# A change to a kernel

A Trainium2 kernel in raw Bass. Each change is traced through the code before it is run; then its result is given, and at the end why.

## The inputs

From the reference program:

~~~python
kernel_name = 'mk_adaln_attn_ffn_d1_seqx_r8_74b6df'
~~~

The reference program's inputs, by name, type and shape:

~~~text
x: float32 [8, 128, 512]
itok_B_14_62: int32 [8]
itok_B_3_7: int32 [8]
L0_cond_W: float32 [512, 512]
L0_cond_b: float32 [512]
L0_cond_lora_A: float32 [64, 512, 16]
L0_cond_lora_B: float32 [64, 512, 16]
L0_attn_Wq: float32 [512, 512]
L0_attn_Wkv: float32 [512, 256]
L0_attn_Wo: float32 [512, 512]
L0_attn_bo: float32 [512]
L0_cond2_A: float32 [8, 512, 16]
L0_cond2_B: float32 [8, 16, 512]
L0_ffn_A: float32 [64, 16, 512]
L0_ffn_B: float32 [64, 512, 16]
L0_ffn_Wr: float32 [64, 512]
~~~

## The kernel

This version passes the check below. Parts that the changes do not touch are left out, as marked.

~~~python
from contextlib import ExitStack
import concourse.bass as bass
from concourse import mybir
F32 = mybir.dt.float32
BF16 = mybir.dt.bfloat16
I32 = mybir.dt.int32
ALU = mybir.AluOpType
ACT = mybir.ActivationFunctionType
AX_X = mybir.AxisListType.X
P = 128
def adaln_attn_ffn_kernel(nc, x, cond_ids, cond2_ids, W, b, lora_A, lora_B, Wq, Wkv, Wo, bo,
                          cond2_A, cond2_B, ffn_A, ffn_B, Wr, out):
    NBATCH, T, D = x.shape
    NPAIR = NBATCH // 2
    R = lora_A.shape[2]
    NLORA, NCOND2 = lora_A.shape[0], cond2_A.shape[0]
    KV = Wkv.shape[1]
    H, G, HD = 32, 8, 16
    REP = H // G
    C = D // P
    K, RF, _ = ffn_A.shape
    NI = K * RF // P
    NH = K * RF
    TOP8 = 2
    SCALE = float(HD) ** -0.5
    LORA_SCALE, FFN_SCALE = 2.0, 2.0
    FAR = -3.0e38
    assert T == P and NBATCH * R == P and G * HD == P and C == REP == 4 and 2 * K == P
    with ExitStack() as ctx:
        def sb(name, shape, dt=F32):
            return ctx.enter_context(nc.sbuf_tensor(name, shape, dt))
        def sem(name):
            return ctx.enter_context(nc.semaphore(name))
        def sems(name):
            return [sem(f"{name}{s}") for s in range(2)]
        ident = sb("ident", [P, P])
        identb = sb("identb", [P, P], BF16)
        causal = sb("causal", [P, 4, P], BF16)
        own = sb("own", [P, NBATCH])
        own2 = sb("own2", [P, NBATCH])
        maxsel = sb("maxsel", [P, G, P], BF16)
        onespad = sb("onespad", [P, 2, 32])
        w_sb = sb("w_sb", [P, C, D])
        wq_sb = sb("wq_sb", [P, C, D])
# ... lines 45 to 50 left out
        la_sb = sb("la_sb", [P, C, NBATCH * R])
        lb_sb = sb("lb_sb", [P, C, NBATCH * R])
        ca_sb = sb("ca_sb", [P, C, NBATCH * R])
        cb_sb = sb("cb_sb", [P, D])
        fa_sb = sb("fa_sb", [P, NI, D])
# ... lines 56 to 58 left out
        wf = sb("wf", [P, C + 2, D + KV])
        bq = sb("bq", [P, REP])
        bkv_bc = wf[:, C + 1, D:D + KV]
        cbT = sb("cbT", [P, C, P])
        woT = sb("woT", [P, C, REP, P])
        wob = sb("wob", [P, REP, P])
        bz = sb("bz", [P, 1])
        faT = sb("faT", [P, C, NH + K])
        mm = sb("mm", [P, NH + K])
        fb_sb = sb("fb_sb", [P, NI, D])
        xs = [sb(f"xs{s}", [P, D]) for s in range(2)]
        xr = [sb(f"xr{s}", [P, D]) for s in range(2)]
        xT = sb("xT", [P, C, 2, P])
        uT = sb("uT", [P, 2, P])
        qT_all = fa_sb[:, :, :].rearrange("p n (r t) -> p n r t", r=REP)
        kn = woT[:, 0:2].rearrange("p a r n -> p (a r n)").rearrange("p (g j d) -> p g j d", g=G, j=G)
        vn = woT[:, 2:4].rearrange("p a r n -> p (a r n)").rearrange("p (g j d) -> p g j d", g=G, j=G)
        zx = wkv_sb[:, :, :].rearrange("p c n -> p (c n)").rearrange("p (n t) -> p n t", n=NBATCH)
        kT_all = sb("kT_all", [P, G, P])
        kTm = [sb(f"kTm{s}", [P, G, P]) for s in range(2)]
        vpad = [sb(f"vpad{s}", [P, G, 32]) for s in range(2)]
        qT = [sb(f"qT{s}", [P, REP, P]) for s in range(2)]
        mx = [sb(f"mx{s}", [P, REP, G]) for s in range(2)]
        mhl = [sb(f"mhl{s}", [P, REP, G, 2], BF16) for s in range(2)]
        mT = [sb(f"mT{s}", [P, 4 * P], BF16) for s in range(2)]
        PT = [PT_fb[:, s * G * 4 * P:(s + 1) * G * 4 * P].rearrange("p (g n) -> p g n", g=G) for s in range(2)]
        rden = sb("rden", [P, 4 * P])
        ctxT = sb("ctxT", [P, REP, 2, P])
        zT = [sb(f"zT{s}", [P, P]) for s in range(2)]
        rs = [sb(f"rs{s}", [P, K]) for s in range(2)]
        rest = [sb(f"rest{s}", [P, K]) for s in range(2)]
        top = [sb(f"top{s}", [P, 8 * TOP8]) for s in range(2)]
# ... lines 91 to 94 left out
        faT_flat = faT[:, :, :].rearrange("p c n -> p (c n)")
        hG = [faT_flat[:, s * NH:(s + 1) * NH] for s in range(2)]
        hGT = [faT_flat[:, (2 + s) * NH:(3 + s) * NH].rearrange("p (i t) -> p i t", i=NI) for s in range(2)]
        fin = [sb(f"fin{s}", [P, D]) for s in range(2)]
        X = [ctx.enter_context(nc.psum_tensor(f"X{s}", [P, 1024], F32)) for s in range(2)]
        CX = [ctx.enter_context(nc.psum_tensor(f"CX{s}", [P, 512], F32)) for s in range(2)]
        DN = [ctx.enter_context(nc.psum_tensor(f"DN{s}", [P, 512], F32)) for s in range(2)]
        bank = [X[0][:, 0:512], X[0][:, 512:1024], X[1][:, 0:512], X[1][:, 512:1024],
                CX[0][:, :], CX[1][:, :], DN[0][:, :], DN[1][:, :]]
        NB = len(bank)
        consts = sem("consts")
        pool_step = sem("pool_step")
        zeroed = sem("zeroed")
# ... lines 108 to 116 left out
        fb_ready = sem("fb_ready")
        pre_ps = sem("pre_ps")
        pre_out = [sem("pre_dve"), sem("pre_act")]
        x_in = sems("x_in")
        xr_in = sems("xr_in")
        xT_ps, xT_ready = sem("xT_ps"), sem("xT_ready")
        u_ps, u_ready = sem("u_ps"), sem("u_ready")
        kv_ps, kv_ready, zx_ps, zx_ready = sem("kv_ps"), sem("kv_ready"), sem("zx_ps"), sem("zx_ready")
        kT_ps, kT_ready, operands = sem("kT_ps"), sem("kT_ready"), sems("operands")
        q_ps, q_ready = sem("q_ps"), sem("q_ready")
        s_ps, max_ready, mhi_ready, m_ready = sems("s_ps"), sems("max_ready"), sems("mhi_ready"), sems("m_ready")
        mT_ps, mT_ready = sems("mT_ps"), sems("mT_ready")
        st_ps, exp_ready, pm_ready = sems("st_ps"), sems("exp_ready"), sems("pm_ready")
# ... lines 130 to 133 left out
        hG_ready, hGT_ps, hGT_ready = sems("hG_ready"), sems("hGT_ps"), sems("hGT_ready")
        o_ps, xb_ready, fin_ready, stored = sems("o_ps"), sems("xb_ready"), sems("fin_ready"), sems("stored")
        fold = [("fold", c, part) for c in range(C + 2) for part in ("q", "kv")]
        jobs = fold + [("bias_cols", 0, ""), ("cbT", 0, "")]
        jobs += [("woT", r, "") for r in range(REP)] + [("faT", i, "") for i in range(NI)] + [("wrT", 0, "")]
        jobs += [("wob", 0, ""), ("bz", 0, "")] + [("mm", n, "") for n in range(3)]
        at = {job[:2] if job[0] != "fold" else job: j for j, job in enumerate(jobs)}
        def job_io(job):
            kind, n, part = job
            o = bank[at[job if kind == "fold" else job[:2]] % NB]
            if kind == "fold" and part == "q":
                return (o.rearrange("p (g r d) -> p r g d", g=G, r=REP),
                        wf[:, n, 0:D].rearrange("p (r g d) -> p r g d", r=REP, g=G))
            if kind == "fold":
                return (o[:, 0:KV].rearrange("p (g t d) -> p t g d", g=G, t=2),
                        wf[:, n, D:D + KV].rearrange("p (t g d) -> p t g d", t=2, g=G))
            if kind == "bias_cols":
                return o[:, 0:REP], bq[:, :]
            if kind == "cbT":
                return o.rearrange("p (c n) -> p c n", c=C), cbT[:, :, :]
            if kind == "woT":
                return o.rearrange("p (c n) -> p c n", c=C), woT[:, :, n, :]
            if kind == "faT":
                return o.rearrange("p (c n) -> p c n", c=C), faT[:, :, n * P:(n + 1) * P]
            if kind == "wrT":
                return o[:, 0:C * K].rearrange("p (c n) -> p c n", c=C), faT[:, :, NH:NH + K]
            if kind == "wob":
                return o.rearrange("p (r n) -> p r n", r=REP), wob[:, :, :]
            if kind == "bz":
                return o[:, 0:1], bz[:, :]
            lo, hi = 512 * n, min(512 * n + 512, NH + K)
            return o[:, 0:hi - lo], mm[:, lo:hi]
        def wait_jobs(eng, n):
            eng.wait_ge(pre_out[0], (n + 1) // 2)
            eng.wait_ge(pre_out[1], n // 2)
        block = ctx.enter_context(nc.Block())
        @block.sync
        def _(sp):
            sp.dma_start(ids[:, 0, :], cond_ids.rearrange("(a n) -> a n", a=1)).then_inc(ids_in, 16)
            sp.dma_start(ids[:, 1, :], cond2_ids.rearrange("(a n) -> a n", a=1)).then_inc(ids_in, 16)
            sp.dma_start(w_sb[:, :, :], W.rearrange("(p c) n -> p c n", c=C)).then_inc(w_in, 16)
            for s in range(2):
                sp.dma_start(xs[s][:, :], x[s]).then_inc(x_in[s], 16)
            sp.wait_ge(ids_in, 32)
            with sp.Fori(0, NBATCH) as n:
                a = sp.value_load(ids[0:1, 0, bass.ds(n, 1)], min_val=0, max_val=NLORA - 1)
                sp.dma_start(lb_sb[:, :, bass.ds(R * n, R)], lora_B[bass.ds(a, 1)].rearrange(
                    "a (p c) r -> p (a c) r", c=C)).then_inc(lora_in, 16)
                sp.dma_start(la_sb[:, :, bass.ds(R * n, R)], lora_A[bass.ds(a, 1)].rearrange(
                    "a (p c) r -> p (a c) r", c=C)).then_inc(lora_in, 16)
            sp.dma_start(wr_sb[:, :], Wr).then_inc(fa_in, 16)
            for c2 in range(2):
                sp.dma_start(fa_sb[K * c2:K * (c2 + 1), :, :],
                             ffn_A.rearrange("k (i c) n -> c k i n", c=2)[c2]).then_inc(fa_in, 16)
            fbv = ffn_B.rearrange("k n r -> k (n r)")
            sp.dma_start(fb_raw[0:K, :], fbv).then_inc(fb_in, 16)
            sp.dma_start(fb_raw[K:2 * K, 0:D * RF - 1], fbv[:, 1:D * RF]).then_inc(fb_in, 16)
            with sp.Fori(0, NPAIR - 1) as i:
                sp.wait_ge(xT_ps, 2 * i + 2)
                for s in range(2):
                    sp.dma_start(xs[s][:, :], x[bass.ds(2 * i + 2 + s, 1)].rearrange("a t n -> (a t) n"))\
                      .then_inc(x_in[s], 16)
            for s in range(2):
                sp.dma_start(xr[s][:, :], x[s]).then_inc(xr_in[s], 16)
            def store(i, s):
                sp.wait_ge(fin_ready[s], i + 1)
                sp.dma_start(out[bass.ds(2 * i + s, 1)].rearrange("a t n -> (a t) n"), fin[s][:, :])\
                  .then_inc(stored[s], 16)
            with sp.Fori(0, NPAIR - 1) as i:
                for s in range(2):
                    store(i, s)
                    sp.dma_start(xr[s][:, :], x[bass.ds(2 * i + 2 + s, 1)].rearrange("a t n -> (a t) n"))\
                      .then_inc(xr_in[s], 16)
            for s in range(2):
                store(NPAIR - 1, s)
            for s in range(2):
                sp.wait_ge(stored[s], 16 * NPAIR)
        @block.gpsimd
        def _(pool):
            steps = [0]
            def then_wait(ins):
                steps[0] += 1
                ins.then_inc(pool_step, 1)
                pool.wait_ge(pool_step, steps[0])
            def band(t, low, high, pattern):
                then_wait(pool.memset(t, 1.0))
                then_wait(pool.affine_select(out=t, in_=t, compare_op=ALU.is_ge, fill=0.0, base=-low,
                                             pattern=[[-a, n] for a, n in pattern], channel_multiplier=1))
                then_wait(pool.affine_select(out=t, in_=t, compare_op=ALU.is_ge, fill=0.0, base=high,
                                             pattern=[[a, n] for a, n in pattern], channel_multiplier=-1))
# ... lines 224 to 227 left out
            then_wait(pool.memset(causal[:, :, :], 0.0))
            then_wait(pool.affine_select(out=causal[:, :, :], in_=causal[:, :, :], compare_op=ALU.is_ge,
                                         fill=FAR, base=0, pattern=[[0, 4], [-1, P]], channel_multiplier=1))
            band(maxsel[:, :, :], 0, 1, [(2, G), (0, P)])
            pool.memset(onespad[:, :, :], 0.0).then_inc(pool_step, 1)
            pool.wait_ge(pool_step, steps[0] + 1)
            pool.memset(onespad[:, 0, 0:HD], 1.0)
# ... lines 235 to 248 left out
            last.then_inc(fb_ready, 1)
            def prepare(i):
                for s in range(2):
                    n = bass.ds(2 * i + s, 1)
                    pool.tensor_tensor(kTm[s][:, :, :], kT_all[:, n, :].broadcast_to([P, G, P]),
                                       own[:, :].unsqueeze(2).broadcast_to([P, G, P]), ALU.mult)
                    pool.tensor_copy(qT[s][:, :, :], qT_all[:, n, :, :].rearrange("p n r t -> p (n r) t"))
                    v = vn[:, n, :, :].rearrange("p n (l e) d -> p (n l) e d", e=2)
                    o = vpad[s][:, :, :].rearrange("p (l e) d -> p l e d", e=2)
                    pool.tensor_copy(o[:, :, 0, 0:HD], v[:, :, 0, :])
                    pool.tensor_copy(o[:, :, 1, HD:2 * HD], v[:, :, 1, :]).then_inc(operands[s], 1)
            def masks(i):
                for u in range(4):
                    for s in range(2):
                        pool.wait_ge(exp_ready[s], 4 * i + u + 1)
                        pool.sem_inc(pool_passed, 1)
                        pt = PT[s][:, 2 * u:2 * u + 2, :].rearrange("p g (r q) -> p (g r) q", q=P)
                        pool.affine_select(out=pt, in_=pt, compare_op=ALU.is_ge, fill=0.0, base=0,
                                           pattern=[[0, 2 * REP], [1, P]], channel_multiplier=-1)\
                            .then_inc(pm_ready[s], 1)
            def residual(i):
                for s in range(2):
                    pool.wait_ge(xr_in[s], 16 * i + 16)
                    pool.tensor_tensor(xr[s][:, :], xr[s][:, :], bo_bc[:, :], ALU.add).then_inc(xb_ready[s], 1)
            pool.wait_ge(zeroed, 1)
            pool.wait_ge(bias_in, 48)
            pool.wait_ge(q_ready, NPAIR)
            pool.wait_ge(kv_ready, NPAIR)
            pool.wait_ge(kT_ready, 1)
            prepare(0)
            with pool.Fori(0, NPAIR - 1) as i:
                residual(i)
# ... lines 281 to 286 left out
        def _(act):
# ... lines 288 to 292 left out
            for g in range(G):
                act.dma_start(wo_sb[HD * g:HD * (g + 1), :, :],
                              Wo.rearrange("(g r d) n -> g d r n", g=G, r=REP)[g]).then_inc(wo_in, 16)
            for j, job in enumerate(jobs):
                if j % 2:
                    act.wait_ge(pre_ps, j + 1)
                    src, dst = job_io(job)
                    act.activation(dst, src, ACT.Copy).then_inc(pre_out[1], 1)
            act.wait_ge(pre_ps, len(jobs))
            act.wait_ge(pre_out[0], (len(jobs) + 1) // 2)
            act.wait_ge(pre_out[1], len(jobs) // 2)
            act.wait_ge(fb_ready, 1)
            with act.Fori(0, NPAIR) as i:
                for s in range(2):
                    act.wait_ge(xT_ps, 2 * i + s + 1)
                    act.activation(xT[:, :, s, :], X[s][:, 0:512].rearrange("p (c t) -> p c t", c=C), ACT.Copy)\
                       .then_inc(xT_ready, 1)
                act.wait_ge(q_ps, i + 1)
                for r in range(REP):
                    last = act.activation(qT_all[:, bass.ds(2 * i, 2), r, :], X[0][:, 2 * r * P:2 * (r + 1) * P]
                                          .rearrange("p (s t) -> p s t", s=2), ACT.Identity, bias=bq[:, r:r + 1])
                last.then_inc(q_ready, 1)
            act.wait_ge(kT_ps, 1)
            act.activation(kT_all[:, :, :], X[0][:, :].rearrange("p (g t) -> p g t", g=G), ACT.Copy).then_inc(kT_ready, 1)
            with act.Fori(0, NPAIR) as i:
                for u in range(4):
                    for s in range(2):
# ... lines 320 to 330 left out
        def _(dve):
            for s in range(2):
                dve.memset(vpad[s][:, :, :], 0.0)
                last = dve.memset(mT[s][:, :], 0.0)
            last.then_inc(zeroed, 1)
            dve.wait_ge(zeroed, 1)
            for j, job in enumerate(jobs):
                if j % 2 == 0:
                    dve.wait_ge(pre_ps, j + 1)
                    src, dst = job_io(job)
                    dve.tensor_copy(dst, src).then_inc(pre_out[0], 1)
            wait_jobs(dve, len(jobs))
            dve.wait_ge(consts, 1)
            dstep = sem("dstep")
            CHAIN = 9
            with dve.Fori(0, NPAIR) as i:
                dve.wait_ge(u_ps, i + 1)
                for s in range(2):
                    last = dve.tensor_scalar(uT[:, s, :], DN[0][:, s * P:(s + 1) * P],
                                             own2[:, bass.ds(2 * i + s, 1)], None, ALU.mult)
                last.then_inc(u_ready, 1)
                dve.wait_ge(kv_ps, i + 1)
                for s in range(2):
                    for t, o in enumerate((kn, vn)):
                        last = dve.tensor_tensor(
# ... lines 356 to 363 left out
                                             own[:, bass.ds(2 * i + s, 1)], ALU.add, ALU.mult)
                last.then_inc(zx_ready, 1)
            dve.wait_ge(zx_ready, NPAIR)
            with dve.Fori(0, NPAIR) as i:
                for u in range(REP):
                    for s in range(2):
                        dve.wait_ge(s_ps[s], 4 * i + u + 1)
# ... lines 371 to 380 left out
                       .then_inc(m_ready[s], 1)
                for s in range(2):
                    dve.wait_ge(mT_ps[s], i + 1)
                    dve.tensor_copy(mT[s][0:2 * G, :], DN[s][0:2 * G, :]).then_inc(mT_ready[s], 1)
                for s in range(2):
                    dve.wait_ge(pv_ps[s], i + 1)
                    dve.reciprocal(rden[:, :], DN[s][:, :]).then_inc(rden_ready[s], 1)
# ... lines 388 to 391 left out
                    dve.wait_ge(ctx_ready[s], i + 1)
                dve.wait_ge(z_ps, i + 1)
                for s in range(2):
                    dve.scalar_tensor_tensor(out=zT[s][:, :], in0=DN[0][:, s * P:(s + 1) * P],
                                             scalar=own[:, bass.ds(2 * i + s, 1)],
                                             in1=zx[:, bass.ds(2 * i + s, 1), :].rearrange("p n t -> p (n t)"),
                                             op0=ALU.mult, op1=ALU.add).then_inc(z_ready[s], 1)
                def step(ins, s, n):
                    ins.then_inc(dstep, 1)
                    dve.wait_ge(dstep, 2 * CHAIN * i + CHAIN * s + n)
                    dve.sem_inc(dve_passed, 1)
# ... lines 403 to 425 left out
                    dve.tensor_tensor(fin[s][:, :], CX[s][:, :], xr[s][:, :], ALU.add).then_inc(fin_ready[s], 1)
        @block.tensor
        def _(pe):
            pe.wait_ge(consts, 1)
            pe.wait_ge(w_in, 48)
            for j, job in enumerate(jobs):
                kind, n, part = job
                o = bank[j % NB]
                if j >= NB:
                    pe.wait_ge(pre_out[j % 2], (j - NB) // 2 + 1)
                if kind == "fold":
                    if n == C and part == "q":
# ... lines 438 to 467 left out
                            last = pe.matmul(o[:, r * P:(r + 1) * P], woT[:, c, r, :], cbT[:, c, :],
                                             start=(c == 0), stop=(c == C - 1))
                elif kind == "bz":
                    for c in range(C):
                        last = pe.matmul(o[:, 0:1], cbT[:, c, :], bo_sb[:, c:c + 1], start=(c == 0), stop=(c == C - 1))
                else:
                    wait_jobs(pe, at[("wrT", 0)] + 1)
# ... lines 475 to 477 left out
                                         start=(c == 0), stop=(c == C - 1))
                last.then_inc(pre_ps, 1)
            wait_jobs(pe, len(jobs))
            pe.wait_ge(zeroed, 1)
            with pe.Fori(0, NPAIR) as i:
                for s in range(2):
                    pe.wait_ge(x_in[s], 16 * i + 16)
                    for c in range(C):
                        last = pe.transpose(X[s][:, c * P:(c + 1) * P], xs[s][:, c::C], ident[:, :])
                    last.then_inc(xT_ps, 1)
                pe.wait_ge(xT_ready, 2 * i + 2)
                for c in range(C):
                    last = pe.matmul(DN[0][:, 0:2 * P], la_sb[:, c, :], xT[:, c, :, :], start=(c == 0), stop=(c == C - 1))
                last.then_inc(u_ps, 1)
                for r in range(REP):
                    o = X[0][:, 2 * r * P:(2 * r + 2) * P]
                    for c in range(C):
                        pe.matmul(o, wf[:, c, r * P:(r + 1) * P], xT[:, c, :, :], start=(c == 0), stop=False)
                    if r == 0:
                        pe.wait_ge(u_ready, i + 1)
                    last = pe.matmul(o, wf[:, C, r * P:(r + 1) * P], uT[:, :, :], start=False, stop=True)
                last.then_inc(q_ps, 1)
                for s in range(2):
                    for c in range(C):
                        pe.matmul(CX[s][:, 0:KV], xT[:, c, s, :], wf[:, c, D:D + KV], start=(c == 0), stop=False)
                    last = pe.matmul(CX[s][:, 0:KV], uT[:, s, :], wf[:, C, D:D + KV], start=False, stop=True)
                last.then_inc(kv_ps, 1)
                for c in range(C):
                    last = pe.matmul(DN[1][:, 0:2 * P], cbT[:, c, :], xT[:, c, :, :], start=(c == 0), stop=(c == C - 1))
                last.then_inc(zx_ps, 1)
                pe.wait_ge(q_ready, i + 1)
            pe.wait_ge(kv_ready, NPAIR)
            for g in range(G):
                last = pe.transpose(X[0][:, g * P:(g + 1) * P], kn[:, g, :, :].rearrange("p j d -> p (j d)"), ident[:, :])
            last.then_inc(kT_ps, 1)
            pe.wait_ge(kT_ready, 1)
            with pe.Fori(0, NPAIR) as i:
                for u in range(REP):
                    for s in range(2):
                        if u == 0:
                            pe.wait_ge(operands[s], i + 1)
                        else:
                            pe.wait_ge(max_ready[s], 4 * i + u)
                        for half in range(2):
                            o = X[s][:, half * 512:(half + 1) * 512]
                            pe.matmul(o, identb[:, :], causal[:, :, :], start=True, stop=False)
                            last = pe.matmul(o, qT[s][:, u, :], kTm[s][:, 4 * half:4 * half + 4, :],
                                             start=False, stop=True)
                        last.then_inc(s_ps[s], 1)
                for s in range(2):
                    pe.wait_ge(m_ready[s], i + 1)
                    for r in range(REP):
                        last = pe.matmul(DN[s][0:2 * G, r * P:(r + 1) * P], mhl[s][:, r, :, :], identb[:, :],
                                         start=True, stop=True)
                    last.then_inc(mT_ps[s], 1)
                for u in range(4):
                    for s in range(2):
                        if u == 0:
                            pe.wait_ge(mT_ready[s], i + 1)
                        else:
                            pe.wait_ge(exp_ready[s], 4 * i + u)
                        for j in range(2):
                            o, g = X[s][:, j * 512:(j + 1) * 512], 2 * u + j
                            pe.matmul(o, maxsel[:, g, :], mT[s][:, :], start=True, stop=False)
                            last = pe.matmul(o, kTm[s][:, g, :], qT[s][:, :, :], start=False, stop=True)
                        last.then_inc(st_ps[s], 1)
                for s in range(2):
                    pe.wait_ge(pm_ready[s], 4 * i + 4)
                    for o, v in ((CX[s], vpad[s]), (DN[s], None)):
                        for e in range(2):
                            for l in range(4):
                                lhsT = v[:, 2 * l + e, :] if v is not None else onespad[:, e, :]
# ... lines 550 to 556 left out
                last.then_inc(z_ps, 1)
                for s in range(2):
                    pe.wait_ge(z_ready[1], i + 1)
                    pe.matmul(DN[s][:, 256:256 + K], zT[s][:, :], mm[:, NH:NH + K], start=True, stop=True)\
                      .then_inc(r_ps[s], 1)
                    for half in range(2):
                        last = pe.matmul(X[s][:, half * 512:(half + 1) * 512], zT[s][:, :],
                                         mm[:, half * 512:(half + 1) * 512], start=True, stop=True)
                    last.then_inc(h_ps[s], 1)
                for s in range(2):
# ... lines 567 to 579 left out
_INS = ['x', 'itok_B_14_62', 'itok_B_3_7', 'L0_cond_W', 'L0_cond_b', 'L0_cond_lora_A', 'L0_cond_lora_B',
        'L0_attn_Wq', 'L0_attn_Wkv', 'L0_attn_Wo', 'L0_attn_bo', 'L0_cond2_A', 'L0_cond2_B',
        'L0_ffn_A', 'L0_ffn_B', 'L0_ffn_Wr']
_OUTS = [((8, 128, 512), 'float32')]
def kernel(**inputs):
# ... lines 585 to 590 left out
    for name in _INS:
        a = _np.ascontiguousarray(inputs[name])
        arrays[f"in_{name}_dram"] = a
        args.append(nc.dram_tensor(f"in_{name}_dram", a.shape, _mybir.dt.from_np(a.dtype), kind="ExternalInput").ap())
    for i, (shape, dtype) in enumerate(_OUTS):
        dt = _mybir.dt.from_np(_np.dtype(dtype))
        args.append(nc.dram_tensor(f"out_{i}_dram", shape, dt, kind="ExternalOutput").ap())
# ... lines 598 to 601 left out
~~~

## The check

Each version is built for the chip and then run in the instruction-level simulator with its race detector on. The run must end, and the outputs must be finite and agree with the reference within bounds. A version can fail by a data race, a semaphore race, a deadlock, NaN or inf, wrong values, a read of memory that it has not written, or a refusal by the build. The simulator fills memory that was never written with NaN and refuses most reads of bytes that still belong to an earlier tile. The race detector takes semaphore waits and drains, with what follows from them, as order. Queue order serves between TensorE's matmuls and transposes, except in the row-tile case below; on another engine it does not order a compute instruction's write after an earlier compute instruction's read, whatever the distance. It also counts as data races, when nothing orders them, two engines on one PSUM bank and 32-partition quadrant, reads included; two matmuls from different row tiles of one tiling mode into one bank and quadrant; and two Pool instructions in which different Q7 cores both read or both write the same 16 partitions, the cores being counted from each operand's start partition. A wait on an engine's compute instruction covers its earlier compute instructions. Most reads of SBUF or PSUM bytes last written under another tensor's name are refused, padding included.

## Change 1, to the kernel above

~~~diff
--- before.py
+++ after.py
@@ -2,6 +2,7 @@
 import concourse.bass as bass
 from concourse import mybir
 F32 = mybir.dt.float32
+F32R = mybir.dt.float32r
 BF16 = mybir.dt.bfloat16
 I32 = mybir.dt.int32
 ALU = mybir.AluOpType
@@ -38,7 +39,8 @@
         causal = sb("causal", [P, 4, P], BF16)
         own = sb("own", [P, NBATCH])
         own2 = sb("own2", [P, NBATCH])
-        maxsel = sb("maxsel", [P, G, P], BF16)
+        odd = sb("odd", [P, 2])
+        maxsel = sb("maxsel", [P, G])
         onespad = sb("onespad", [P, 2, 32])
         w_sb = sb("w_sb", [P, C, D])
         wq_sb = sb("wq_sb", [P, C, D])
@@ -70,21 +72,23 @@
         xr = [sb(f"xr{s}", [P, D]) for s in range(2)]
         xT = sb("xT", [P, C, 2, P])
         uT = sb("uT", [P, 2, P])
-        qT_all = fa_sb[:, :, :].rearrange("p n (r t) -> p n r t", r=REP)
-        kn = woT[:, 0:2].rearrange("p a r n -> p (a r n)").rearrange("p (g j d) -> p g j d", g=G, j=G)
-        vn = woT[:, 2:4].rearrange("p a r n -> p (a r n)").rearrange("p (g j d) -> p g j d", g=G, j=G)
+        w_flat, wq_flat = w_sb[:, :, :].rearrange("p c n -> p (c n)"), wq_sb[:, :, :].rearrange("p c n -> p (c n)")
+        q_parts = sb("q_parts", [P, 2, 2, REP * P])
+        q_flat = q_parts[:, :, :, :].rearrange("p a s n -> p (a s n)")
+        kn = w_flat[:, 0:G * P].rearrange("p (g j d) -> p g j d", g=G, j=G)
+        vn = w_flat[:, G * P:2 * G * P].rearrange("p (g j d) -> p g j d", g=G, j=G)
+        k_parts = [t.rearrange("p (g e t) -> p g e t", g=G, e=2) for t in (wq_flat, q_flat)]
         zx = wkv_sb[:, :, :].rearrange("p c n -> p (c n)").rearrange("p (n t) -> p n t", n=NBATCH)
-        kT_all = sb("kT_all", [P, G, P])
-        kTm = [sb(f"kTm{s}", [P, G, P]) for s in range(2)]
+        QX = [sb(f"QX{s}", [P, G // 2, REP * P], F32R) for s in range(2)]
+        KX = [sb(f"KX{s}", [P, G, P], F32R) for s in range(2)]
         vpad = [sb(f"vpad{s}", [P, G, 32]) for s in range(2)]
-        qT = [sb(f"qT{s}", [P, REP, P]) for s in range(2)]
+        q_dram = nc.dram_tensor("q_dram", [2, NBATCH, P, REP * P], F32, kind="Internal").ap()
+        k_dram = nc.dram_tensor("k_dram", [2, G, P, 2, P], F32, kind="Internal").ap()
         mx = [sb(f"mx{s}", [P, REP, G]) for s in range(2)]
         mhl = [sb(f"mhl{s}", [P, REP, G, 2], BF16) for s in range(2)]
-        mT = [sb(f"mT{s}", [P, 4 * P], BF16) for s in range(2)]
         PT = [PT_fb[:, s * G * 4 * P:(s + 1) * G * 4 * P].rearrange("p (g n) -> p g n", g=G) for s in range(2)]
-        rden = sb("rden", [P, 4 * P])
-        ctxT = sb("ctxT", [P, REP, 2, P])
-        zT = [sb(f"zT{s}", [P, P]) for s in range(2)]
+        rden, ctxT, fin = cb_sb, xT, xs
+        zT = [uT[:, s, :] for s in range(2)]
         rs = [sb(f"rs{s}", [P, K]) for s in range(2)]
         rest = [sb(f"rest{s}", [P, K]) for s in range(2)]
         top = [sb(f"top{s}", [P, 8 * TOP8]) for s in range(2)]
@@ -95,7 +99,6 @@
         faT_flat = faT[:, :, :].rearrange("p c n -> p (c n)")
         hG = [faT_flat[:, s * NH:(s + 1) * NH] for s in range(2)]
         hGT = [faT_flat[:, (2 + s) * NH:(3 + s) * NH].rearrange("p (i t) -> p i t", i=NI) for s in range(2)]
-        fin = [sb(f"fin{s}", [P, D]) for s in range(2)]
         X = [ctx.enter_context(nc.psum_tensor(f"X{s}", [P, 1024], F32)) for s in range(2)]
         CX = [ctx.enter_context(nc.psum_tensor(f"CX{s}", [P, 512], F32)) for s in range(2)]
         DN = [ctx.enter_context(nc.psum_tensor(f"DN{s}", [P, 512], F32)) for s in range(2)]
@@ -122,8 +125,9 @@
         xT_ps, xT_ready = sem("xT_ps"), sem("xT_ready")
         u_ps, u_ready = sem("u_ps"), sem("u_ready")
         kv_ps, kv_ready, zx_ps, zx_ready = sem("kv_ps"), sem("kv_ready"), sem("zx_ps"), sem("zx_ready")
-        kT_ps, kT_ready, operands = sem("kT_ps"), sem("kT_ready"), sems("operands")
-        q_ps, q_ready = sem("q_ps"), sem("q_ready")
+        kT_ps, khigh_ready, klow_ready, k_stored = sem("kT_ps"), sem("khigh_ready"), sem("klow_ready"), sem("k_stored")
+        q_ps, qhigh_ready, qlow_ready, q_stored = sem("q_ps"), sem("qhigh_ready"), sem("qlow_ready"), sem("q_stored")
+        qk_in, vpad_ready = sems("qk_in"), sems("vpad_ready")
         s_ps, max_ready, mhi_ready, m_ready = sems("s_ps"), sems("max_ready"), sems("mhi_ready"), sems("m_ready")
         mT_ps, mT_ready = sems("mT_ps"), sems("mT_ready")
         st_ps, exp_ready, pm_ready = sems("st_ps"), sems("exp_ready"), sems("pm_ready")
@@ -134,13 +138,16 @@
         hG_ready, hGT_ps, hGT_ready = sems("hG_ready"), sems("hGT_ps"), sems("hGT_ready")
         o_ps, xb_ready, fin_ready, stored = sems("o_ps"), sems("xb_ready"), sems("fin_ready"), sems("stored")
         fold = [("fold", c, part) for c in range(C + 2) for part in ("q", "kv")]
-        jobs = fold + [("bias_cols", 0, ""), ("cbT", 0, "")]
+        jobs = fold + [("bias_cols", 0, ""), ("cbT", 0, ""), ("bz", 0, "")]
+        NFIRST = len(jobs)
         jobs += [("woT", r, "") for r in range(REP)] + [("faT", i, "") for i in range(NI)] + [("wrT", 0, "")]
-        jobs += [("wob", 0, ""), ("bz", 0, "")] + [("mm", n, "") for n in range(3)]
+        jobs += [("wob", 0, "")] + [("mm", n, "") for n in range(3)]
         at = {job[:2] if job[0] != "fold" else job: j for j, job in enumerate(jobs)}
+        def job_bank(j):
+            return bank[j % NB] if j < NFIRST else bank[(j - NFIRST + 2) % NB]
         def job_io(job):
             kind, n, part = job
-            o = bank[at[job if kind == "fold" else job[:2]] % NB]
+            o = job_bank(at[job if kind == "fold" else job[:2]])
             if kind == "fold" and part == "q":
                 return (o.rearrange("p (g r d) -> p r g d", g=G, r=REP),
                         wf[:, n, 0:D].rearrange("p (r g d) -> p r g d", r=REP, g=G))
@@ -188,18 +195,44 @@
             fbv = ffn_B.rearrange("k n r -> k (n r)")
             sp.dma_start(fb_raw[0:K, :], fbv).then_inc(fb_in, 16)
             sp.dma_start(fb_raw[K:2 * K, 0:D * RF - 1], fbv[:, 1:D * RF]).then_inc(fb_in, 16)
+            sp.sem_inc(q_stored, 16)
+            def store_q(i):
+                sp.wait_ge(qlow_ready, i + 1)
+                for a in range(2):
+                    sp.dma_start(q_dram[a, bass.ds(2 * i, 2)].rearrange("n p f -> p n f"), q_parts[:, a, :, :])\
+                      .then_inc(q_stored, 16)
             with sp.Fori(0, NPAIR - 1) as i:
                 sp.wait_ge(xT_ps, 2 * i + 2)
                 for s in range(2):
                     sp.dma_start(xs[s][:, :], x[bass.ds(2 * i + 2 + s, 1)].rearrange("a t n -> (a t) n"))\
                       .then_inc(x_in[s], 16)
+                store_q(i)
+            store_q(NPAIR - 1)
+            sp.wait_ge(khigh_ready, 1)
+            sp.dma_start(k_dram[0].rearrange("g p e t -> p g e t"), k_parts[0]).then_inc(k_stored, 16)
+            sp.wait_ge(klow_ready, 1)
+            sp.dma_start(k_dram[1].rearrange("g p e t -> p g e t"), k_parts[1]).then_inc(k_stored, 16)
             for s in range(2):
                 sp.dma_start(xr[s][:, :], x[s]).then_inc(xr_in[s], 16)
+            def load_qk(i, s):
+                for a, (qa, ka) in enumerate(((0, 0), (0, 1), (1, 0))):
+                    rows, n = slice(32 * a, 32 * a + 32), bass.ds(2 * i + s, 1)
+                    sp.dma_start(QX[s][rows, :, :].bitcast(F32),
+                                 q_dram[qa, n].rearrange("n (j x) f -> x (n j) f", x=32)).then_inc(qk_in[s], 16)
+                    sp.dma_start(KX[s][rows, :, :].bitcast(F32).rearrange("x (j e) t -> x j (e t)", e=2),
+                                 k_dram[ka, n].rearrange("n (j x) e t -> x (n j) (e t)", x=32)).then_inc(qk_in[s], 16)
+            sp.wait_ge(q_stored, 32 * NPAIR + 16)
+            sp.wait_ge(k_stored, 32)
+            for s in range(2):
+                load_qk(0, s)
             def store(i, s):
                 sp.wait_ge(fin_ready[s], i + 1)
                 sp.dma_start(out[bass.ds(2 * i + s, 1)].rearrange("a t n -> (a t) n"), fin[s][:, :])\
                   .then_inc(stored[s], 16)
             with sp.Fori(0, NPAIR - 1) as i:
+                for s in range(2):
+                    sp.wait_ge(st_ps[s], 4 * i + 4)
+                    load_qk(i + 1, s)
                 for s in range(2):
                     store(i, s)
                     sp.dma_start(xr[s][:, :], x[bass.ds(2 * i + 2 + s, 1)].rearrange("a t n -> (a t) n"))\
@@ -228,7 +261,11 @@
             then_wait(pool.memset(causal[:, :, :], 0.0))
             then_wait(pool.affine_select(out=causal[:, :, :], in_=causal[:, :, :], compare_op=ALU.is_ge,
                                          fill=FAR, base=0, pattern=[[0, 4], [-1, P]], channel_multiplier=1))
-            band(maxsel[:, :, :], 0, 1, [(2, G), (0, P)])
+            band(maxsel[:, :], 3 * 32, 3 * 32 + 1, [(2, G)])
+            then_wait(pool.tensor_tensor(odd[:, 0:1], own[:, 0:1], own[:, 2:3], ALU.add))
+            for n in (4, 6):
+                then_wait(pool.tensor_tensor(odd[:, 0:1], odd[:, 0:1], own[:, n:n + 1], ALU.add))
+            then_wait(pool.tensor_scalar(odd[:, 1:2], odd[:, 0:1], -1.0, 1.0, ALU.mult, ALU.add))
             pool.memset(onespad[:, :, :], 0.0).then_inc(pool_step, 1)
             pool.wait_ge(pool_step, steps[0] + 1)
             pool.memset(onespad[:, 0, 0:HD], 1.0)
@@ -249,14 +286,10 @@
             last.then_inc(fb_ready, 1)
             def prepare(i):
                 for s in range(2):
-                    n = bass.ds(2 * i + s, 1)
-                    pool.tensor_tensor(kTm[s][:, :, :], kT_all[:, n, :].broadcast_to([P, G, P]),
-                                       own[:, :].unsqueeze(2).broadcast_to([P, G, P]), ALU.mult)
-                    pool.tensor_copy(qT[s][:, :, :], qT_all[:, n, :, :].rearrange("p n r t -> p (n r) t"))
-                    v = vn[:, n, :, :].rearrange("p n (l e) d -> p (n l) e d", e=2)
+                    v = vn[:, bass.ds(2 * i + s, 1), :, :].rearrange("p n (l e) d -> p (n l) e d", e=2)
                     o = vpad[s][:, :, :].rearrange("p (l e) d -> p l e d", e=2)
                     pool.tensor_copy(o[:, :, 0, 0:HD], v[:, :, 0, :])
-                    pool.tensor_copy(o[:, :, 1, HD:2 * HD], v[:, :, 1, :]).then_inc(operands[s], 1)
+                    pool.tensor_copy(o[:, :, 1, HD:2 * HD], v[:, :, 1, :]).then_inc(vpad_ready[s], 1)
             def masks(i):
                 for u in range(4):
                     for s in range(2):
@@ -272,9 +305,7 @@
                     pool.tensor_tensor(xr[s][:, :], xr[s][:, :], bo_bc[:, :], ALU.add).then_inc(xb_ready[s], 1)
             pool.wait_ge(zeroed, 1)
             pool.wait_ge(bias_in, 48)
-            pool.wait_ge(q_ready, NPAIR)
             pool.wait_ge(kv_ready, NPAIR)
-            pool.wait_ge(kT_ready, 1)
             prepare(0)
             with pool.Fori(0, NPAIR - 1) as i:
                 residual(i)
@@ -293,27 +324,32 @@
             for g in range(G):
                 act.dma_start(wo_sb[HD * g:HD * (g + 1), :, :],
                               Wo.rearrange("(g r d) n -> g d r n", g=G, r=REP)[g]).then_inc(wo_in, 16)
-            for j, job in enumerate(jobs):
-                if j % 2:
-                    act.wait_ge(pre_ps, j + 1)
-                    src, dst = job_io(job)
-                    act.activation(dst, src, ACT.Copy).then_inc(pre_out[1], 1)
-            act.wait_ge(pre_ps, len(jobs))
-            act.wait_ge(pre_out[0], (len(jobs) + 1) // 2)
-            act.wait_ge(pre_out[1], len(jobs) // 2)
-            act.wait_ge(fb_ready, 1)
+            def act_jobs(first, end):
+                for j in range(first, end):
+                    if j % 2:
+                        act.wait_ge(pre_ps, j + 1)
+                        src, dst = job_io(jobs[j])
+                        act.activation(dst, src, ACT.Copy).then_inc(pre_out[1], 1)
+            act_jobs(0, NFIRST)
+            wait_jobs(act, NFIRST)
             with act.Fori(0, NPAIR) as i:
                 for s in range(2):
                     act.wait_ge(xT_ps, 2 * i + s + 1)
                     act.activation(xT[:, :, s, :], X[s][:, 0:512].rearrange("p (c t) -> p c t", c=C), ACT.Copy)\
                        .then_inc(xT_ready, 1)
                 act.wait_ge(q_ps, i + 1)
+                act.wait_ge(q_stored, 32 * i + 16)
                 for r in range(REP):
-                    last = act.activation(qT_all[:, bass.ds(2 * i, 2), r, :], X[0][:, 2 * r * P:2 * (r + 1) * P]
-                                          .rearrange("p (s t) -> p s t", s=2), ACT.Identity, bias=bq[:, r:r + 1])
-                last.then_inc(q_ready, 1)
+                    act.activation(q_parts[:, 0, :, r * P:(r + 1) * P].bitcast(F32R),
+                                   X[0][:, 2 * r * P:2 * (r + 1) * P].rearrange("p (s t) -> p s t", s=2),
+                                   ACT.Identity, bias=bq[:, r:r + 1]).then_inc(qhigh_ready, 1)
             act.wait_ge(kT_ps, 1)
-            act.activation(kT_all[:, :, :], X[0][:, :].rearrange("p (g t) -> p g t", g=G), ACT.Copy).then_inc(kT_ready, 1)
+            for e in range(2):
+                last = act.activation(k_parts[0][:, :, e, :].bitcast(F32R), X[0][:, :].rearrange("p (g t) -> p g t", g=G),
+                                      ACT.Copy, scale=odd[:, e:e + 1])
+            last.then_inc(khigh_ready, 1)
+            act_jobs(NFIRST, len(jobs))
+            act.wait_ge(fb_ready, 1)
             with act.Fori(0, NPAIR) as i:
                 for u in range(4):
                     for s in range(2):
@@ -331,16 +367,20 @@
         def _(dve):
             for s in range(2):
                 dve.memset(vpad[s][:, :, :], 0.0)
-                last = dve.memset(mT[s][:, :], 0.0)
+                last = dve.memset(QX[s][96:128, :, :].bitcast(F32), 0.0)
             last.then_inc(zeroed, 1)
-            dve.wait_ge(zeroed, 1)
-            for j, job in enumerate(jobs):
-                if j % 2 == 0:
-                    dve.wait_ge(pre_ps, j + 1)
-                    src, dst = job_io(job)
-                    dve.tensor_copy(dst, src).then_inc(pre_out[0], 1)
-            wait_jobs(dve, len(jobs))
+            def dve_jobs(first, end):
+                for j in range(first, end):
+                    if j % 2 == 0:
+                        dve.wait_ge(pre_ps, j + 1)
+                        src, dst = job_io(jobs[j])
+                        dve.tensor_copy(dst, src).then_inc(pre_out[0], 1)
+            dve_jobs(0, NFIRST)
+            wait_jobs(dve, NFIRST)
             dve.wait_ge(consts, 1)
+            for s in range(2):
+                last = dve.tensor_copy(KX[s][96:128, :, :], maxsel[96:128, :].unsqueeze(2).broadcast_to([32, G, P]))
+            last.then_inc(zeroed, 1)
             dstep = sem("dstep")
             CHAIN = 9
             with dve.Fori(0, NPAIR) as i:
@@ -349,6 +389,14 @@
                     last = dve.tensor_scalar(uT[:, s, :], DN[0][:, s * P:(s + 1) * P],
                                              own2[:, bass.ds(2 * i + s, 1)], None, ALU.mult)
                 last.then_inc(u_ready, 1)
+                for r in range(REP):
+                    dve.wait_ge(qhigh_ready, 4 * i + r + 1)
+                    last = dve.scalar_tensor_tensor(
+                        out=q_parts[:, 1, :, r * P:(r + 1) * P].bitcast(F32R),
+                        in0=X[0][:, 2 * r * P:2 * (r + 1) * P].rearrange("p (s t) -> p s t", s=2),
+                        scalar=bq[:, r:r + 1], in1=q_parts[:, 0, :, r * P:(r + 1) * P],
+                        op0=ALU.add, op1=ALU.subtract)
+                last.then_inc(qlow_ready, 1)
                 dve.wait_ge(kv_ps, i + 1)
                 for s in range(2):
                     for t, o in enumerate((kn, vn)):
@@ -364,6 +412,15 @@
                                              own[:, bass.ds(2 * i + s, 1)], ALU.add, ALU.mult)
                 last.then_inc(zx_ready, 1)
             dve.wait_ge(zx_ready, NPAIR)
+            dve.wait_ge(khigh_ready, 1)
+            dve.wait_ge(q_stored, 32 * NPAIR + 16)
+            for e in range(2):
+                last = dve.scalar_tensor_tensor(
+                    out=k_parts[1][:, :, e, :].bitcast(F32R), in0=X[0][:, :].rearrange("p (g t) -> p g t", g=G),
+                    scalar=odd[:, e:e + 1], in1=k_parts[0][:, :, e, :], op0=ALU.mult, op1=ALU.subtract)
+            last.then_inc(klow_ready, 1)
+            dve_jobs(NFIRST, len(jobs))
+            wait_jobs(dve, len(jobs))
             with dve.Fori(0, NPAIR) as i:
                 for u in range(REP):
                     for s in range(2):
@@ -381,7 +438,8 @@
                        .then_inc(m_ready[s], 1)
                 for s in range(2):
                     dve.wait_ge(mT_ps[s], i + 1)
-                    dve.tensor_copy(mT[s][0:2 * G, :], DN[s][0:2 * G, :]).then_inc(mT_ready[s], 1)
+                    for j in range(G // 2):
+                        dve.tensor_copy(QX[s][96:96 + 2 * G, j, :], DN[s][96:96 + 2 * G, :]).then_inc(mT_ready[s], 1)
                 for s in range(2):
                     dve.wait_ge(pv_ps[s], i + 1)
                     dve.reciprocal(rden[:, :], DN[s][:, :]).then_inc(rden_ready[s], 1)
@@ -392,7 +450,7 @@
                     dve.wait_ge(ctx_ready[s], i + 1)
                 dve.wait_ge(z_ps, i + 1)
                 for s in range(2):
-                    dve.scalar_tensor_tensor(out=zT[s][:, :], in0=DN[0][:, s * P:(s + 1) * P],
+                    dve.scalar_tensor_tensor(out=zT[s], in0=DN[0][:, s * P:(s + 1) * P],
                                              scalar=own[:, bass.ds(2 * i + s, 1)],
                                              in1=zx[:, bass.ds(2 * i + s, 1), :].rearrange("p n t -> p (n t)"),
                                              op0=ALU.mult, op1=ALU.add).then_inc(z_ready[s], 1)
@@ -426,12 +484,51 @@
                     dve.tensor_tensor(fin[s][:, :], CX[s][:, :], xr[s][:, :], ALU.add).then_inc(fin_ready[s], 1)
         @block.tensor
         def _(pe):
+            def over_x():
+                wait_jobs(pe, NFIRST)
+                with pe.Fori(0, NPAIR) as i:
+                    for s in range(2):
+                        pe.wait_ge(x_in[s], 16 * i + 16)
+                        for c in range(C):
+                            last = pe.transpose(X[s][:, c * P:(c + 1) * P], xs[s][:, c::C], ident[:, :])
+                        last.then_inc(xT_ps, 1)
+                    pe.wait_ge(xT_ready, 2 * i + 2)
+                    for c in range(C):
+                        last = pe.matmul(DN[0][:, 0:2 * P], la_sb[:, c, :], xT[:, c, :, :], start=(c == 0), stop=(c == C - 1))
+                    last.then_inc(u_ps, 1)
+                    for r in range(REP):
+                        o = X[0][:, 2 * r * P:(2 * r + 2) * P]
+                        for c in range(C):
+                            pe.matmul(o, wf[:, c, r * P:(r + 1) * P], xT[:, c, :, :], start=(c == 0), stop=False)
+                        if r == 0:
+                            pe.wait_ge(u_ready, i + 1)
+                        last = pe.matmul(o, wf[:, C, r * P:(r + 1) * P], uT[:, :, :], start=False, stop=True)
+                    last.then_inc(q_ps, 1)
+                    for s in range(2):
+                        for c in range(C):
+                            pe.matmul(CX[s][:, 0:KV], xT[:, c, s, :], wf[:, c, D:D + KV], start=(c == 0), stop=False)
+                        last = pe.matmul(CX[s][:, 0:KV], uT[:, s, :], wf[:, C, D:D + KV], start=False, stop=True)
+                    last.then_inc(kv_ps, 1)
+                    for c in range(C):
+                        last = pe.matmul(DN[1][:, 0:2 * P], cbT[:, c, :], xT[:, c, :, :], start=(c == 0), stop=(c == C - 1))
+                    last.then_inc(zx_ps, 1)
+                    pe.wait_ge(qlow_ready, i + 1)
+                pe.wait_ge(kv_ready, NPAIR)
+                for g in range(G):
+                    last = pe.transpose(X[0][:, g * P:(g + 1) * P], kn[:, g, :, :].rearrange("p j d -> p (j d)"), ident[:, :])
+                last.then_inc(kT_ps, 1)
+                pe.wait_ge(zx_ready, NPAIR)
             pe.wait_ge(consts, 1)
             pe.wait_ge(w_in, 48)
             for j, job in enumerate(jobs):
                 kind, n, part = job
-                o = bank[j % NB]
-                if j >= NB:
+                o = job_bank(j)
+                if j == NFIRST:
+                    over_x()
+                if NFIRST <= j < NFIRST + NB:
+                    if j == NFIRST + NB - 2:
+                        pe.wait_ge(klow_ready, 1)
+                elif j >= NB:
                     pe.wait_ge(pre_out[j % 2], (j - NB) // 2 + 1)
                 if kind == "fold":
                     if n == C and part == "q":
@@ -478,71 +575,39 @@
                                          start=(c == 0), stop=(c == C - 1))
                 last.then_inc(pre_ps, 1)
             wait_jobs(pe, len(jobs))
-            pe.wait_ge(zeroed, 1)
-            with pe.Fori(0, NPAIR) as i:
-                for s in range(2):
-                    pe.wait_ge(x_in[s], 16 * i + 16)
-                    for c in range(C):
-                        last = pe.transpose(X[s][:, c * P:(c + 1) * P], xs[s][:, c::C], ident[:, :])
-                    last.then_inc(xT_ps, 1)
-                pe.wait_ge(xT_ready, 2 * i + 2)
-                for c in range(C):
-                    last = pe.matmul(DN[0][:, 0:2 * P], la_sb[:, c, :], xT[:, c, :, :], start=(c == 0), stop=(c == C - 1))
-                last.then_inc(u_ps, 1)
-                for r in range(REP):
-                    o = X[0][:, 2 * r * P:(2 * r + 2) * P]
-                    for c in range(C):
-                        pe.matmul(o, wf[:, c, r * P:(r + 1) * P], xT[:, c, :, :], start=(c == 0), stop=False)
-                    if r == 0:
-                        pe.wait_ge(u_ready, i + 1)
-                    last = pe.matmul(o, wf[:, C, r * P:(r + 1) * P], uT[:, :, :], start=False, stop=True)
-                last.then_inc(q_ps, 1)
-                for s in range(2):
-                    for c in range(C):
-                        pe.matmul(CX[s][:, 0:KV], xT[:, c, s, :], wf[:, c, D:D + KV], start=(c == 0), stop=False)
-                    last = pe.matmul(CX[s][:, 0:KV], uT[:, s, :], wf[:, C, D:D + KV], start=False, stop=True)
-                last.then_inc(kv_ps, 1)
-                for c in range(C):
-                    last = pe.matmul(DN[1][:, 0:2 * P], cbT[:, c, :], xT[:, c, :, :], start=(c == 0), stop=(c == C - 1))
-                last.then_inc(zx_ps, 1)
-                pe.wait_ge(q_ready, i + 1)
-            pe.wait_ge(kv_ready, NPAIR)
-            for g in range(G):
-                last = pe.transpose(X[0][:, g * P:(g + 1) * P], kn[:, g, :, :].rearrange("p j d -> p (j d)"), ident[:, :])
-            last.then_inc(kT_ps, 1)
-            pe.wait_ge(kT_ready, 1)
+            pe.wait_ge(zeroed, 2)
             with pe.Fori(0, NPAIR) as i:
                 for u in range(REP):
                     for s in range(2):
                         if u == 0:
-                            pe.wait_ge(operands[s], i + 1)
+                            pe.wait_ge(qk_in[s], 6 * 16 * (i + 1))
                         else:
                             pe.wait_ge(max_ready[s], 4 * i + u)
                         for half in range(2):
-                            o = X[s][:, half * 512:(half + 1) * 512]
-                            pe.matmul(o, identb[:, :], causal[:, :, :], start=True, stop=False)
-                            last = pe.matmul(o, qT[s][:, u, :], kTm[s][:, 4 * half:4 * half + 4, :],
-                                             start=False, stop=True)
+                            pe.matmul(X[s][:, half * 512:(half + 1) * 512], identb[:, :], causal[:, :, :],
+                                      start=True, stop=False)
+                            for j in (2 * half, 2 * half + 1):
+                                last = pe.matmul(X[s][:, j * 2 * P:(j + 1) * 2 * P], QX[s][0:96, j, u * P:(u + 1) * P],
+                                                 KX[s][0:96, 2 * j:2 * j + 2, :], start=False, stop=(j % 2 == 1))
                         last.then_inc(s_ps[s], 1)
                 for s in range(2):
                     pe.wait_ge(m_ready[s], i + 1)
                     for r in range(REP):
-                        last = pe.matmul(DN[s][0:2 * G, r * P:(r + 1) * P], mhl[s][:, r, :, :], identb[:, :],
+                        last = pe.matmul(DN[s][96:96 + 2 * G, r * P:(r + 1) * P], mhl[s][:, r, :, :], identb[:, :],
                                          start=True, stop=True)
                     last.then_inc(mT_ps[s], 1)
                 for u in range(4):
                     for s in range(2):
-                        if u == 0:
-                            pe.wait_ge(mT_ready[s], i + 1)
-                        else:
+                        pe.wait_ge(mT_ready[s], 4 * i + u + 1)
+                        if u:
                             pe.wait_ge(exp_ready[s], 4 * i + u)
                         for j in range(2):
-                            o, g = X[s][:, j * 512:(j + 1) * 512], 2 * u + j
-                            pe.matmul(o, maxsel[:, g, :], mT[s][:, :], start=True, stop=False)
-                            last = pe.matmul(o, kTm[s][:, g, :], qT[s][:, :, :], start=False, stop=True)
+                            last = pe.matmul(X[s][:, j * 512:(j + 1) * 512], KX[s][:, 2 * u + j, :], QX[s][:, u, :],
+                                             start=True, stop=True)
                         last.then_inc(st_ps[s], 1)
                 for s in range(2):
                     pe.wait_ge(pm_ready[s], 4 * i + 4)
+                    pe.wait_ge(vpad_ready[s], i + 1)
                     for o, v in ((CX[s], vpad[s]), (DN[s], None)):
                         for e in range(2):
                             for l in range(4):
@@ -557,10 +622,10 @@
                 last.then_inc(z_ps, 1)
                 for s in range(2):
                     pe.wait_ge(z_ready[1], i + 1)
-                    pe.matmul(DN[s][:, 256:256 + K], zT[s][:, :], mm[:, NH:NH + K], start=True, stop=True)\
+                    pe.matmul(DN[s][:, 256:256 + K], zT[s], mm[:, NH:NH + K], start=True, stop=True)\
                       .then_inc(r_ps[s], 1)
                     for half in range(2):
-                        last = pe.matmul(X[s][:, half * 512:(half + 1) * 512], zT[s][:, :],
+                        last = pe.matmul(X[s][:, half * 512:(half + 1) * 512], zT[s],
                                          mm[:, half * 512:(half + 1) * 512], start=True, stop=True)
                     last.then_inc(h_ps[s], 1)
                 for s in range(2):
~~~

### Trace

**1. Hunks in order.**
- F32R is added. `maxsel` becomes F32 [P, G], and `odd` is new.
- `kn`/`vn` move onto `w_sb`. `k_parts` overlays `wq_sb` and `q_parts`.
- `QX`/`KX` (F32R) replace `qT`/`kTm`/`mT`. `q_dram` and `k_dram` are new.
- `rden, ctxT, fin` become `cb_sb, xT, xs`, and `zT` becomes slices of `uT`.
- Semaphores `qhigh_ready`, `qlow_ready`, `q_stored`, `khigh_ready`, `klow_ready`, `k_stored`, `qk_in` and `vpad_ready` are new.
- The job list puts `bz` right after `cbT`. `NFIRST` splits the list, and `job_bank` shifts the banks.
- SP stores q and k parts and loads `QX`/`KX`.
- Pool builds the new `maxsel` and `odd`, and `prepare` shrinks.
- ACT writes the high parts into `q_parts[:, 0]` and `k_parts[0]`.
- DVE writes the low parts and copies the maxima to `QX[96:112]`.
- PE moves the x loop into `over_x`. Score matmuls use 96 or 128 rows, and the maxima go to `DN[s][96:112]`.

**2. Job numbers.** `fold` has (4+2)*2 = 12 jobs, 0 to 11. `bias_cols` is 12, `cbT` 13, `bz` 14, so NFIRST = 15. `hG` has NH columns made of two 512 halves, so NH = 1024 and NI = 8. The total is 15+4+8+1+1+3 = 32. Even jobs are copied by DVE, odd ones by ACT. `wait_jobs(eng, 15)` asks for 8 and 7, which matches.

**3. Banks of the second part.** Jobs 15 to 22 take banks 2,3,4,5,6,7,0,1. Job 21 is the first on X[0], and `j == NFIRST + NB - 2` = 21 waits `klow_ready`. Banks 2 and 3 were last read by ACT's xT copies, which `xT_ready` closes. Banks 4 and 5 close with `kv_ready`, and 6 and 7 with `u_ready` and `zx_ready`. Job 23 has the bank of job 15 and waits `pre_out[1] >= 8`, which is job 15's copy. This part is sound.

**4. What does `bz` read, at its new place?** Its branch is `last = pe.matmul(o[:, 0:1], cbT[:, c, :], bo_sb[:, c:c + 1], ...)`. `cbT` is written by job 13's copy, which ACT makes after `pre_ps >= 14`. PE waits before job 14: `elif j >= NB: pe.wait_ge(pre_out[14 % 2], (14 - 8) // 2 + 1)`, that is `pre_out[0] >= 4`. This is DVE's copy of job 6. It says nothing of ACT's seventh copy. The `bz` branch has no wait of its own; the branch after it does (`else: wait_jobs(pe, at[("wrT", 0)] + 1)`).

Before the change `bz` stood behind `wob`, whose branch also reads `cbT` and `woT`. Any wait there is in left-out lines, but it now comes after `bz` in program order. The left-out waits of jobs up to 13 cannot cover job 13's own copy, because ACT starts that copy only on the increment that ends job 13. So PE's read of `cbT` and ACT's write of it are unordered. PE in practice reaches job 14 at once and reads `cbT` before its first write.

**5. Is the split of q sound in PSUM?** ACT runs r = 0 to 3, each reading `X[0][:, 2 * r * P:2 * (r + 1) * P]`: columns 0:256, 256:512, 512:768, 768:1024. A bank holds 512 fp32, so r = 0 and 1 share the first bank, and r = 2 and 3 the second. Each activation increments `qhigh_ready`. DVE at r = 0 waits `4 * i + r + 1` = 1 and then reads X[0] columns 0:256. ACT goes on to r = 1 on the same bank with no wait on DVE.

The Trainium skill's PSUM page says that ACT and DVE reads in one bank and quadrant collide, disjoint columns included. The same holds for r = 2 against r = 3, at i = 0, at i = 1 (count 5, ACT on r = 1) and at i = 3 (count 13). No other semaphore orders ACT's r = 1 after DVE's r = 0: `qlow_ready` is incremented after all four, and ACT does not wait on it between them. This is a second unordered pair.

**6. `q_stored`.** SP adds 16 first, and ACT at i = 0 needs 16. At i = 1 it needs 48 = 16 + two stores. The stores of trip i wait `qlow_ready >= i + 1`, so no later store can fill an earlier wait. The last wait is 32*4+16 = 144, matching 16 + 8*16. The DMA page asks for a semaphore that is 0 at its first DMA use, and here it is 16. Whether the builder objects is not shown.

**7. K parts.** `wq_flat` and `q_flat` hold 2048 columns = 8*2*128. ACT writes the first after the folds are done. DVE waits `khigh_ready` and the 144 before overwriting `q_parts`. Both read X[0], but in sequence. Clean.

**8. Loads and layout.** `load_qk` makes 6 DMAs per s, and PE waits 96*(i+1). The next load waits `st_ps >= 4 * i + 4`, after all reads of QX and KX, and the following trip's load comes after PE's next wait has been met. `odd[:, 0]` sums own columns 0, 2, 4, 6, giving even groups for e = 0, which agrees with KX row 2j+e. The `maxsel` band gives ones at p = 96+2g and 97+2g, the rows of the hi/lo pair. QX rows 112 to 127 stay 0, and KX rows there are 0.

**9. Aliases.** `fin = xs`: the transposes of x end before `over_x` ends. `rden = cb_sb` is written after the `cbT` transposes. `zT` over `uT` is written after the q, kv and K phases. `ctxT = xT` likewise. No fault shows in the printed lines.

**10. Maxima.** The output `DN[s][96:112]` starts at 96 with 16 columns, a legal column tile. DVE makes four copies per s, and PE waits `mT_ready >= 4 * i + u + 1`. u = 0 needs only j = 0, the copy its matmul reads. Sound.

**11. Weighing.** Two faults are certain by ordering. The earliest is `bz` reading `cbT` with no wait on ACT's copy of job 13. Next is ACT and DVE reading one bank of X[0] in the q split. The first could also surface as a read of unwritten SBUF, since PE gets there early, but no wait orders either pair, and the second is purely a race. The forecast is a data race report.

Verdict before the run: it fails with a data race (chance of passing: 4 in 100).

### Result

The version read memory that it had not written, or went out of bounds.

~~~text
RuntimeError: Attempt to read data for sbuf tensor cbT (id: 31) accessed memory that's uninitialized
~~~

## Trying a fix

Step 4 found this: `cbT` in the message is what job 14, `bz`, reads while PE holds only `pre_out[0] >= 4`. It needs ACT's seventh copy. Step 5's missing wait, ACT and DVE sharing a bank of `X[0]`, is mended too.

~~~diff
--- before.py
+++ after.py
@@ -391,5 +391,5 @@
                 last.then_inc(u_ready, 1)
                 for r in range(REP):
-                    dve.wait_ge(qhigh_ready, 4 * i + r + 1)
+                    dve.wait_ge(qhigh_ready, 4 * i + 4)
                     last = dve.scalar_tensor_tensor(
                         out=q_parts[:, 1, :, r * P:(r + 1) * P].bitcast(F32R),
@@ -566,4 +566,5 @@
                                              start=(c == 0), stop=(c == C - 1))
                 elif kind == "bz":
+                    wait_jobs(pe, at[("cbT", 0)] + 1)
                     for c in range(C):
                         last = pe.matmul(o[:, 0:1], cbT[:, c, :], bo_sb[:, c:c + 1], start=(c == 0), stop=(c == C - 1))
~~~

`wait_jobs(pe, 14)` asks for 7 and 7, all from jobs 0 to 13 already issued, so no deadlock. With `4 * i + 4` DVE reads `X[0]` only after ACT's fourth read, and ACT's next trip lies behind `qlow_ready`. What remains is whatever the early stop hid: a left-out wait for `bo_sb`, the overlays, or the float32r values. A pass is somewhat likelier than not. Chance of passing: 66 in 100.

The patched version passed the check.

The run confirms the two hunks together; neither was tested alone, so the second fault is not proven by a run, and the patched version was not run on a chip. The `wait_jobs` hunk cures the fault, though `pre_out[1] >= 7` alone would do. "PE holds only `pre_out[0] >= 4`" is false: job 13 had waited `pre_out[1] >= 3`. `4 * i + 4` over-orders: `4 * i + 2` serves r = 0 and 1, so their overlap with ACT's second bank is given up.

## Why change 1 failed

The rule that decides the result is the check's refusal of a read of never-written memory. In the kernel before the change, `bz` was job 28, and the bank waits already covered the copy: job 27's `pre_out[1] >= 10` counts beyond the seventh that matters.

A chip could be harmed (not run): the Trainium skill's architecture overview says that engines run independently unless a semaphore stands between them, so `bz` could take stale SBUF bytes.

The trace in hindsight. Step 4's counts hold. Step 11 went wrong. It noted that the fault "could also surface as a read of unwritten SBUF" and still forecast a race because nothing ordered the pair. Step 4 had already said that PE "reads `cbT` before its first write", and ACT cannot start the copy until the increment with which PE moves on; the refused read is what the simulator meets.

Step 5's second fault is real by the check's bank rule, though no run shows it separately.

Step 3 misstates bank 3: the xT copies read only `X[s][:, 0:512]`, so bank 3, last used by job 11, is closed by `wait_jobs(pe, NFIRST)` in `over_x`.

To carry over. When a job moves earlier in a list shared by several engines, check that its waits cover the write of every operand it reads, not only the reuse of its PSUM bank. If the missing wait guards the first write of a buffer and the reader gets there before the writer can start, expect an unwritten read before a race report.
